# A change to a kernel

A Trainium2 kernel in raw Bass. Each change is traced through the code before it is run; then its result is given, and at the end why.

## The kernel

This version passes the check below. Parts that the changes do not touch are left out, as marked.

~~~python
from contextlib import ExitStack
import concourse.bass as bass
from concourse import mybir
ALU = mybir.AluOpType
ACT = mybir.ActivationFunctionType
F32 = mybir.dt.float32
BF16 = mybir.dt.bfloat16
I32 = mybir.dt.int32
AX = mybir.AxisListType
P = 128
U = 16
# ... lines 12 to 18 stand in the diff
class Chain:
    def __init__(self, eng, sem):
        self.eng, self.sem, self.n = eng, sem, 0
    def __call__(self, ins):
# ... lines 23 to 25 left out
def build(nc, x, src, dst, gnn_w, gnn_b, w_gat, att_src, att_dst, b_gat, ln_gamma, ln_beta,
          ew1, eb1, ew2, eb2, edges2, out):
    N, D = x.shape
    NB = -(-N // P)
    TAIL = N - (NB - 1) * P
    KD = D // P
    NE, _, HID = ew1.shape
    KH = HID // P
    HE = w_gat.shape[1]
    NH = HE // NE
    GW = HE + 2 * NH
# ... lines 37 to 43 stand in the diff
    PAIRS = NB // 2
    assert 4 * LAPS * U + sum(LAST) == C1 and max(LAST) <= U and len(LAST) <= 4 and 0 < REST1 <= C1
    assert E2 == P * COLS2 and COLS2 == 1024
    assert NB % 2 == 0 and N < 1 << SRC_BITS
    table = nc.dram_tensor("feature_table", (NB * P, D), F32).ap()
    gat_table = nc.dram_tensor("attention_table", (NB * P, GW), F32).ap()
# ... lines 50 to 56 stand in the diff
    with ExitStack() as ctx:
        def sb(name, shape, dt=F32):
            return ctx.enter_context(nc.sbuf_tensor(name, shape, dt))
# ... lines 60 to 73 left out
        ps = ctx.enter_context(nc.psum_tensor("ps", [P, 8, 512], F32))
        acc = sb("acc", [P, NB * D])
        iota = sb("iota", [P, P])
        ident = sb("ident", [P, P])
        lower = sb("lower", [P, P])
        ones = sb("ones", [P, P])
        zeros = sb("zeros", [P, P])
# ... lines 81 to 88 stand in the diff
        dinv = sb("dinv", [P, NB])
        onehot = sb("onehot", [P, 2, U, P])
        work = sb("work", [P, 2 * U * D])
        stats = sb("stats", [P, NB, 6])
        mv = sb("mv", [P, NB, 2])
        rstd = sb("rstd", [P, NB])
        eps = sb("eps", [P, 1])
        gw_sb = sb("gw_sb", [P, 3, KD, D])
# ... lines 97 to 130 left out
        s_c, s_iota = sem("constants_ready"), sem("iota_done")
        s_w = sem("weights_loaded")
        with nc.Block() as block:
            @block.gpsimd
            def _(pool):
# ... lines 136 to 143 left out
                nc.gpsimd.memset(lower[:], 1.0).then_inc(s_iota, 1)
# ... lines 145 to 147 left out
                nc.gpsimd.affine_select(out=lower[:], in_=lower[:], compare_op=ALU.is_gt, fill=0.0,
                                        base=0, pattern=[[1, P]], channel_multiplier=-1).then_inc(s_c, 1)
            @block.sync
            def _(sp):
                for i in range(3):
                    sp.dma_start(gw_sb[:, i], gnn_w[i].rearrange("(k p) n -> p k n", p=P)).then_inc(s_w, 16)
                    sp.dma_start(gb_sb[:, i], gnn_b[i].rearrange("(a n) -> a n", a=1).broadcast_to([P, D])).then_inc(s_w, 16)
                sp.dma_start(wg_sb[:, :, 0:HE], w_gat.rearrange("(k p) n -> p k n", p=P)).then_inc(s_w, 16)
                for i, v in enumerate((att_src.rearrange("h e -> (h e)"), att_dst.rearrange("h e -> (h e)"),
                                       b_gat, ln_gamma, ln_beta)):
                    sp.dma_start(row16[:, i], v.rearrange("(a n) -> a n", a=1).broadcast_to([P, HE])).then_inc(s_w, 16)
# ... lines 159 to 165 left out
        def make_hots(dve, rows, halves, lo16, hi16, s_made, s_free, loops, ahead, beside):
            lo, hi = hot_tiles(rows)
            dve.sem_inc(s_free, 2)
            per = halves // loops
            assert per * loops == halves and per % 2 == 0
            for c in range(loops):
                ahead(c)
                with dve.Fori(c * per // 2, (c + 1) * per // 2) as g:
                    for a in range(2):
                        dve.wait_ge(s_free, g * 2 + (a + 1))
# ... lines 176 to 178 left out
                        nc.vector.tensor_tensor(hi[a], iota_rep[0:rows, 0:NB],
                                                hi16[0:rows, at].unsqueeze(1).broadcast_to([rows, NB, U]),
                                                ALU.is_equal).then_inc(s_made, 1)
                        beside(g * 2 + a)
        def count_hots(pe, rows, halves, to, s_made, s_free, s_done):
            lo, hi = hot_tiles(rows)
            nc.tensor.matmul(to, ident[:], zeros[:, 0:NB], start=True, stop=False)
            with pe.Fori(0, halves // 2) as g:
                for a in range(2):
                    pe.wait_ge(s_made, g * 2 + (a + 1))
                    for k in range(U):
                        mm = nc.tensor.matmul(to, lo[a][:, :, k], hi[a][:, :, k], start=False, stop=False)
                    mm.then_inc(s_free, 1)
            nc.tensor.matmul(to, ident[:], zeros[:, 0:NB], start=False, stop=True).then_inc(s_done, 1)
# ... lines 193 to 214 left out
        def sort_keys(dve, link, keys, C, upper, bits, flips, t, s_turn, s_back, first=0):
# ... lines 216 to 251 left out
        def turn_keys(pe, keys, C, s_turn, s_back, first=0):
# ... lines 253 to 258 left out
            for k in range(7):
                for side, steps in ((0, k + 1), (1, depth)):
                    turned += 1
                    pe.wait_ge(s_turn, turned)
                    for j in range(C // P):
                        mm = nc.tensor.transpose(flat[side][:, j * P:(j + 1) * P], a[:, j * P:(j + 1) * P], ident[:])
# ... lines 265 to 267 left out
        class SecondGraph:
            def __init__(self):
                C = COLS2
                at = [P * U // 2, 0]
                def area(n, dt=F32, of=0):
                    home = (work[:], HG[:].rearrange("p b f -> p (b f)"))[of]
                    a = home[:, at[of]:at[of] + n]
                    at[of] += n
                    assert at[of] <= (2 * U * D, NB * GW)[of]
                    return a.bitcast(dt) if dt != F32 else a
# ... lines 278 to 291 left out
            def begin(self):
# ... lines 293 to 297 left out
            def on_sync(self, sp):
                sp.dma_start(self.dst_i, edges2[1].rearrange("(p c) -> p c", p=P)).then_inc(self.s_in, 16)
                sp.dma_start(self.src_i, edges2[0].rearrange("(p c) -> p c", p=P)).then_inc(self.s_in, 16)
                sp.dma_start(first_dram[0:E2].rearrange("(p a b) f -> p a (b f)", p=P, a=32),
                             zeros[:].unsqueeze(1).broadcast_to([P, 32, P])).then_inc(self.s_z, 16)
                sp.dma_start(run_dram[E2:E2 + P], zeros[:, 0:RW]).then_inc(self.s_z, 16)
            def on_tensor(self, pe):
# ... lines 305 to 307 left out
                nc.tensor.matmul(ps[:, 4, 0:1], self.down, self.one[5], start=True, stop=True).then_inc(self.s_shd, 1)
                pe.wait_ge(self.s_sh, 2)
                nc.tensor.matmul(ps[:, 4, 1:2], self.up, self.one[1], start=True, stop=True).then_inc(self.s_shd, 1)
                pe.wait_ge(self.s_cc, 1)
                nc.tensor.matmul(ps[:, 6, 0:NB], ones[:], self.cnt, start=True, stop=True)
                nc.tensor.matmul(ps[:, 6, NB:2 * NB], lower[:], self.cnt, start=True, stop=True).then_inc(self.s_pre, 1)
            def on_vector(self, dve):
                C = COLS2
                link = Chain(dve, self.s_d)
                dst_i, src_i, tmp_i, dst_f, firsts, column = (
                    self.dst_i, self.src_i, self.tmp_i, self.dst_f, self.firsts, self.column)
                lo16, hi16, down, up, t, dump = self.lo16, self.hi16, self.down, self.up, self.t, self.dump
                cnt, tot, incl, base, begin, has = self.cnt, self.tot, self.incl, self.base, self.first_of, self.has
# ... lines 321 to 340 left out
                for h in range(C // U):
# ... lines 342 to 346 left out
                    nc.vector.tensor_tensor(hi[h % 2], iota_rep[0:P, 0:NB],
                                            hi16[:, at].unsqueeze(1).broadcast_to([P, NB, U]),
                                            ALU.is_equal).then_inc(self.s_hot, 1)
# ... lines 350 to 364 left out
                prev, cont, nxt, nof, firstf, last, fixable, tt0, tt1, tt2, tt3, _ = self.one
# ... lines 366 to 382 left out
                dve.wait_ge(self.s_shd, 1)
# ... lines 384 to 388 left out
                dve.wait_ge(self.s_shd, 2)
# ... lines 390 to 436 left out
        def order_and_normalise(src_ap, dst_ap):
            at = [P * U // 2]
            def area(n, dt=F32):
                a = work[:, at[0]:at[0] + n]
                at[0] += n
                return a.bitcast(dt) if dt != F32 else a
            C, CK = C1, 2048
            PADDED = -(-C // (2 * U)) * 2 * U
            HALVES = PADDED // U
            assert HALVES == NB
            src_i = idx[0][:]
            dst_i, tmp_i, column = area(C, I32), area(C, I32), area(C)
            rises = dst_f = tmp_i.bitcast(F32)
            keep = keep1[:]
# ... lines 451 to 460 stand in the diff
            free = HG[:].rearrange("p b f -> p (b f)")
            upper = free[:, 0:CK // 2]
            lo16 = idx[1][:, 0:PADDED // 2].bitcast(BF16)
            hi16 = free[:, 0:PADDED // 2].bitcast(BF16)
            assert CK // 2 <= second.column_at and PADDED // 2 <= COLS2
            (s_pad, s_in, s_src, s_d, s_all, s_brk, s_turn, s_back, s_sorted, s_kept, s_keyed, s_hot, s_free, s_cnt, s_cc,
             s_pre, s_sh, s_shd, s_sq, s_z, s_col, s_d2, s_d3, s_st, s_ag, s_sqr, s_ready, s_tw) = (
# ... lines 468 to 478 left out
            with nc.Block() as block:
                @block.sync
                def _(sp):
                    sp.wait_ge(s_pad, 1)
                    most = P - 16
                    def edges(to, v, s_to):
                        for p0, p1 in ((0, most), (most, P - 1)):
                            sp.dma_start(to[p0:p1], v[p0 * C:p1 * C].rearrange("(p c) -> p c", c=C)).then_inc(s_to, 16)
                        sp.dma_start(to[P - 1:P, 0:REST1], v[(P - 1) * C:E1].rearrange("(p c) -> p c", p=1)).then_inc(s_to, 16)
# ... lines 488 to 519 left out
                def _(pe):
                    pe.wait_ge(s_all, 1)
                    nc.tensor.matmul(ps[:, 0, 0:1], ones[:], breaks, start=True, stop=True).then_inc(s_brk, 1)
# ... lines 523 to 526 left out
            with nc.Block() as block:
                @block.sync
                def _(sp):
                    def run():
                        sp.wait_ge(s_sorted, 1)
                        sp.dma_start(key_dram.rearrange("(p c) -> p c", p=P), sorted_in(keys, CK).bitcast(I32)).then_inc(s_kept, 16)
                        sp.wait_ge(s_kept, 16)
                        sp.dma_start(dst_i, key_dram[0:E1P].rearrange("(p c) -> p c", p=P)).then_inc(s_keyed, 16)
# ... lines 535 to 557 left out
            with nc.Block() as block:
                @block.sync
                def _(sp):
# ... lines 561 to 567 stand in the diff
                        end = (c + 1) * PER
                        for s, mine in zip(s_t0, (by_dve, by_act)):
                            sp.wait_ge(s, sum(b < end for b in mine))
# ... lines 571 to 577 stand in the diff
                    link = Chain(dve, s_d3)
                    link(nc.vector.tensor_scalar(tmp_i, dst_i, P - 1, None, ALU.bitwise_and))
                    nc.vector.memset(lo16[:, C:PADDED], float(NO_DST))
                    nc.vector.memset(hi16[:, C:PADDED], float(NO_DST))
# ... lines 582 to 584 left out
                    make_hots(dve, P, HALVES, lo16, hi16, s_hot, s_free, CHUNKS,
                              lambda c: dve.wait_ge(s_xc[c], 32 if c == CHUNKS - 1 else 16),
                              lambda b: nc.vector.bn_stats(stats[:, bass.ds(b, 1)].rearrange("p a s -> p (a s)"),
                                                           acc[:, bass.ds(b * D, D)]).then_inc(s_st, 1))
# ... lines 589 to 601 left out
                        nc.vector.tensor_scalar(acc[:, b * D:(b + 1) * D], acc[:, b * D:(b + 1) * D],
                                                rstd[:, b:b + 1], shift[:, b:b + 1], ALU.mult, ALU.add).then_inc(s_t0[0], 1)
                    nc.vector.memset(down, 0.0)
# ... lines 605 to 636 stand in the diff
                    link(nc.vector.tensor_copy(fix_at[:], tt0))
                    dve.wait_ge(s_pre, 1)
                    link(nc.vector.tensor_copy(tot, ps[:, 6, 0:NB]))
                    link(nc.vector.tensor_tensor_scan(incl, tot, tot, 0.0, ALU.add, ALU.max))
                    link(nc.vector.tensor_tensor(base, incl, tot, ALU.subtract))
                    link(nc.vector.tensor_tensor(begin, base, ps[:, 6, NB:2 * NB], ALU.add))
                    link(nc.vector.tensor_scalar(has, cnt, 1.0, None, ALU.min))
                    link(nc.vector.tensor_tensor(t, begin, cnt, ALU.add))
                    link(nc.vector.tensor_scalar(t, t, -float(E1P + 1), None, ALU.add))
                    link(nc.vector.tensor_tensor(t, t, has, ALU.mult))
                    link(nc.vector.tensor_scalar(t, t, float(E1P), None, ALU.add))
                    link(nc.vector.tensor_copy(take1[:], t))
                @block.tensor
                def _(pe):
                    count_hots(pe, P, HALVES, ps[:, 5, 0:NB], s_hot, s_free, s_cnt)
                    pe.wait_ge(s_cc, 1)
# ... lines 653 to 662 stand in the diff
                    nc.scalar.activation(rstd[:], mv[:, :, 1], ACT.Sqrt, bias=eps[:, 0:1]).then_inc(s_sqr, 1)
                    act.wait_ge(s_cc, 1)
                    nc.scalar.activation(dinv[:], cnt, ACT.Sqrt, bias=ones[:, 0:1]).then_inc(s_sq, 1)
# ... lines 666 to 672 left out
        rows_in = [acc[:, r * wide:(r + 1) * wide].rearrange("p (c f) -> p c f", f=D) for r in range(4)]
        outs = [acc[:, r * wide:(r + 1) * wide].rearrange("p (c f) -> p c f", f=D) for r in (4, 5)]
        outs += [work[:, r * wide:(r + 1) * wide].rearrange("p (c f) -> p c f", f=D) for r in range(2)]
        assert 6 * wide <= NB * D and U * D == 8 * 512
# ... lines 677 to 684 stand in the diff
        def turn_pair(n, r, s_from, s_free, s_to):
            nc.tensor.wait_ge(s_from, n + 1)
            nc.tensor.wait_ge(s_free, n + 1)
            for a in range(2):
                for k in range(KD):
                    mm = nc.tensor.transpose(ps[:, r, (a * KD + k) * P:(a * KD + k + 1) * P],
                                             zst[:, r, a, k * P:(k + 1) * P], ident[:])
            mm.then_inc(s_to, 1)
        s_row = [ctx.enter_context(nc.semaphore(f"rows_in{r}")) for r in range(4)]
        s_node = [ctx.enter_context(nc.semaphore(f"node_sums_in{r}")) for r in range(4)]
        s_fixin, s_fixo = ctx.enter_context(nc.semaphore("gnn_fix_rows_in")), ctx.enter_context(nc.semaphore("gnn_fix_rows_out"))
        def layer(l):
            last = l == 2
            if l == 0:
                second.begin()
            sums_out = outs[0:2] if l == 0 else outs
            S = len(sums_out)
            HELD = 8 if l == 0 else U
            FREE = HELD // 4
# ... lines 704 to 706 left out
            s_out = [sem(f"sums_out{r}" + n_) for r in range(S)]
            s_stg, s_tick, s_c, s_free = (sem(c + n_) for c in (
                "indices_staged", "pool_tick", "columns_summed", "four_copied"))
            s_carry, s_fixd = sem("carries" + n_), sem("fix_done" + n_)
            s_self = [sem(f"own_rows_in{r}" + n_) for r in range(4)]
            s_z, s_zp, s_zt, s_y, s_v, s_u, s_a, s_o = (sem(c + n_) for c in (
                "added", "transposed", "transposed_copied", "weighted", "biased", "activated", "pair_done", "pair_out"))
            s_xi = [sem(f"x_in{r}" + n_) for r in range(4)]
            s_xt = sem("x_tail_in" + n_)
            tails = [(4 * LAPS + j, j, LAPS, size, 4 * LAPS * U + sum(LAST[:j])) for j, size in enumerate(LAST)]
            groups = lambda size: -(-size // 4)
# ... lines 718 to 731 stand in the diff
                            act.wait_ge(s_c, begun + (4 * U + 2 + 4 * j + w - (size == LAST[-1] and j == groups(size) - 1)))
# ... lines 733 to 740 stand in the diff
                        for r in range(4):
                            copies_of(g * (4 * U) + r * U, r % S, g * (4 // S) + r // S, U)
                            put(g * 4 + (4 + r), r)
                    for r in range(4):
                        copies_of((LAPS - 1) * 4 * U + r * U, r % S, (LAPS - 1) * (4 // S) + r // S, U)
                    for m, r, uses, size, c in tails:
                        copies_of(c, m % S, m // S, size)
                    act.sem_inc(s_zt, 4)
                    act.sem_inc(s_u, 4)
                    def turned(n, r):
                        act.wait_ge(s_zp, n + 5)
                        act.wait_ge(s_y, n + 1)
                        nc.scalar.copy(flat2(zt[:, r]), ps[:, r]).then_inc(s_zt, 1)
# ... lines 754 to 756 left out
                    def keep(n, r):
# ... lines 758 to 763 left out
                    skewed(act, PAIRS, (0, turned), *([] if last else [(4, activate), (5, keep)]), period=4)
                @block.gpsimd
                def _(pool):
                    pool.sem_inc(s_c, 4 * U)
                    def gather(m, r):
                        pool.wait_ge(s_stg, m + 1)
# ... lines 770 to 800 stand in the diff
                        for b in (2 * n, 2 * n + 1):
                            nc.gpsimd.indirect_dma_start(
                                out=acc[:, b * D:(b + 1) * D], out_offset=None, in_=sums_dram,
                                in_offset=bass.IndirectOffsetOnAxis(ap=take1[:, b:b + 1], axis=0)).then_inc(s_node[n % 4], 16)
                @block.tensor
                def _(pe):
                    if l == 0:
                        second.on_tensor(pe)
# ... lines 809 to 815 stand in the diff
                        for a in range(2):
                            for k in range(KD):
                                mm = nc.tensor.transpose(ps[:, r, (a * KD + k) * P:(a * KD + k + 1) * P],
                                                         zst[:, r, a, k * P:(k + 1) * P], ident[:])
                        mm.then_inc(s_zp, 1)
                    def weigh(n, r):
                        pe.wait_ge(s_zt, n + 5)
                        pe.wait_ge(s_v, n + 1)
                        for a in range(2):
                            for k in range(KD):
                                mm = nc.tensor.matmul(ps[:, 4 + r, a * D:(a + 1) * D], zt[:, r, a, k * P:(k + 1) * P],
                                                      gw_sb[:, l, k], start=(k == 0), stop=(k == KD - 1),
                                                      skip_group_check=True)
                        mm.then_inc(s_y, 1)
# ... lines 830 to 838 stand in the diff
                            if k % HELD_BY == 0:
                                for j in range(k // 4, min(k + HELD_BY, size + 3) // 4):
                                    before_it = held_by[j % FREE]
# ... lines 842 to 859 stand in the diff
                        dve.wait_ge(s_zp, n + 1)
                        dve.wait_ge(s_node[r], n * 8 + (node_base[r] + 32 - 8 * r))
                        dve.wait_ge(s_self[r], n * 4 + (16 - 4 * r))
                        nc.vector.tensor_tensor(flat2(zst[:, r]), acc[:, bass.ds(n * 2 * D, 2 * D)], flat2(selfs[:, r]),
                                                ALU.add).then_inc(s_z, 1)
# ... lines 865 to 872 left out
                    def keep(n, r):
# ... lines 874 to 879 left out
                    def moments_of(n, r):
                        dve.wait_ge(s_a, n + 5)
                        for a in range(2):
                            b = n * 2 + a
                            nc.vector.bn_stats(stats[:, bass.ds(b, 1)].rearrange("p a s -> p (a s)"),
                                               acc[:, bass.ds(b * D, D)])
                    skewed(dve, PAIRS, (0, add), (3, bias), *([(4, keep), (5, moments_of)] if last else []), period=4)
                @block.sync
                def _(sp):
                    if l == 0:
                        second.on_sync(sp)
                    for r in range(S):
# ... lines 892 to 905 stand in the diff
                            hold(sp, s_z, n - 3)
                        sp.dma_start(selfs[:, r], table[bass.ds(n * 2 * P, 2 * P)].rearrange("(a p) f -> p a f", p=P)).then_inc(s_self[r], 16)
                    def load_x(n, r):
# ... lines 909 to 916 left out
                        sp.dma_start(xin[:, r], x[bass.ds(n * 2 * P, 2 * P)].rearrange("(a p) f -> p a f", p=P)).then_inc(s_xi[r], 16)
                    def store(n, r):
                        hold(sp, s_a, n + 5)
                        sp.dma_start(dest[bass.ds(n * 2 * P, 2 * P)].rearrange("(a p) f -> p a f", p=P),
                                     acc[:, bass.ds(n * 2 * D, 2 * D)].rearrange("p (a f) -> p a f", a=2)).then_inc(s_o, 16)
                    if last:
                        for r in range(S):
                            sp.wait_ge(s_out[r], chunks_out[r])
                    skewed(sp, PAIRS, (0, own), *([(1, load_x)] if last else []), (9, store), period=4)
                    sp.wait_ge(s_o, 16 * PAIRS)
                    if l == 0:
                        sp.wait_ge(second.s_z, 32)
# ... lines 929 to 946 left out
        with nc.Block() as block:
# ... lines 948 to 974 left out
            def _(pool):
                for n in range(PAIRS):
                    pool.wait_ge(s_hc, n + 3)
                    for b in (2 * n, 2 * n + 1):
                        nc.gpsimd.indirect_dma_start(
                            out=first_dram, out_offset=bass.IndirectOffsetOnAxis(ap=put_at[:, b:b + 1], axis=0),
                            in_=HG[:, b, CH:GW], in_offset=None).then_inc(s_put, 16)
                pool.wait_ge(s_put, 16 * NB)
            @block.scalar
            def _(act):
# ... lines 985 to 987 left out
                def turned(n, r):
# ... lines 989 to 991 left out
                    nc.scalar.copy(flat2(zt[:, r]), ps[:, r]).then_inc(s_xt, 1)
                skewed(act, PAIRS, (0, turned))
            @block.tensor
            def _(pe):
# ... lines 996 to 998 left out
                def heads(n, r):
                    pe.wait_ge(s_xt, n + 3)
                    pe.wait_ge(s_hc, n + 1)
                    for a in range(2):
                        for k in range(KD):
                            mm = nc.tensor.matmul(ps[:, 2 + r, a * GW:(a + 1) * GW], zt[:, r, a, k * P:(k + 1) * P],
                                                  wg_sb[:, k], start=(k == 0), stop=(k == KD - 1), skip_group_check=True)
                    mm.then_inc(s_h, 1)
                skewed(pe, PAIRS, (2, heads), (0, lambda n, r: turn_pair(n, r, s_xn, s_xt, s_xp)))
            @block.sync
            def _(sp):
# ... lines 1010 to 1014 left out
                sp.dma_start(b2.rearrange("p e n -> p (e n)"), eb2.rearrange("(a e) n -> a (e n)", a=1).broadcast_to([P, NE * D])).then_inc(s_ew, 16)
                def store(n, r):
                    hold(sp, s_xt, n + 3)
                    sp.dma_start(xnt_dram[bass.ds(n * 2, 2)].rearrange("a p f -> p a f"), zt[:, r]).then_inc(s_xo[r], 16)
# ... lines 1019 to 1026 left out
        CC = P
        NC = COLS2 // CC
        at = [0]
        def area(*shape):
            n = 1
            for d in shape:
                n *= d
            a = acc[:, at[0]:at[0] + n]
            at[0] += n
            names = "abcd"[:len(shape)]
            return a.rearrange(f"p ({' '.join(names)}) -> p {' '.join(names)}", **dict(zip(names[1:], shape[1:])))
# ... lines 1038 to 1045 left out
        tails = area(3, CH)
        ends_m, ends_s = area(P + 1), area(P + 1)
        ends_e, ends_x, ends_t = area(2, P), area(P), area(P)
        fix, fixed = stats_flat[:, 0:RW], stats_flat[:, RW:2 * RW]
# ... lines 1050 to 1053 left out
        SPANS = ((0, 6), (6, 17), (17, 32), (32, PAIRS))
# ... lines 1055 to 1077 left out
        both = free[:, o:o + 2 * NB * NH].rearrange("p (w b h) -> p w b h", w=2, b=NB)
# ... lines 1079 to 1098 left out
        s_out = [sem(f"chunk_out{r}") for r in range(2)]
# ... lines 1100 to 1108 left out
        s_tail, s_tailt, s_ende, s_endt, s_fixd, s_fixe, s_fixo = (sem(c) for c in (
            "tails_ready", "tails_turned", "ends_scores", "ends_exps", "ends_turned", "fix_scores", "fix_exps"))
        s_end2, s_fixed = sem("ends_to_turn"), sem("fix_done")
        s_c = sem("edge_chain")
# ... lines 1113 to 1118 left out
        with nc.Block() as block:
            @block.gpsimd
            def _(pool):
                nc.gpsimd.indirect_dma_start(
                    out=first_lead, out_offset=None, in_=gat_table,
                    in_offset=bass.IndirectOffsetOnAxis(ap=lead[:, 0:1], axis=0)).then_inc(s_lead, 16)
                for i in range(NC):
                    if i >= 2:
                        pool.wait_ge(s_took, i - 1)
                    for c in range(CC):
                        nc.gpsimd.indirect_dma_start(
                            out=rows[:, i % 2, c], out_offset=None, in_=gat_table,
                            in_offset=bass.IndirectOffsetOnAxis(ap=idx[1][:, i * CC + c:i * CC + c + 1], axis=0),
# ... lines 1132 to 1134 left out
                nc.gpsimd.indirect_dma_start(
                    out=fix, out_offset=None, in_=run_dram,
                    in_offset=bass.IndirectOffsetOnAxis(ap=lead[:, 1:2], axis=0)).then_inc(s_fixrow, 16)
# ... lines 1138 to 1142 left out
                for b in range(NB):
                    nc.gpsimd.indirect_dma_start(
                        out=node_rows[:, b], out_offset=None, in_=run_dram,
                        in_offset=bass.IndirectOffsetOnAxis(ap=take_at[:, b:b + 1], axis=0)).then_inc(s_node[group_of(b // 2)], 16)
# ... lines 1147 to 1190 left out
            def _(pe):
                def down(g, x):
                    pe.wait_ge(s_gl, g * NE + (x + 3))
                    pe.wait_ge(s_yc, g * NE + (x + 1))
                    for a in range(2):
                        to = ps[:, 4 + x % 2, a * D:(a + 1) * D]
                        for m in range(KH):
                            mm = nc.tensor.matmul(to, hid[:, x % 2, m, a * P:(a + 1) * P], w2[:, x, m],
                                                  start=(m == 0), stop=(m == KH - 1), skip_group_check=True)
                    mm.then_inc(s_dn, 1)
                def body(g, r, uses, before_last=lambda: None):
                    pe.wait_ge(s_xt[r], uses * 16)
                    for x in range(NE):
                        pe.wait_ge(s_gl, g * NE + (x + 1))
                        for m in range(KH):
                            for k in range(KD):
                                mm = nc.tensor.matmul(
# ... lines 1208 to 1218 left out
                def turn_tails():
                    pe.wait_ge(s_tail, 1)
                    for j in range(3):
                        mm = nc.tensor.transpose(ps[0:CH, 6, j * P:(j + 1) * P], tails[:, j], ident[:])
# ... lines 1223 to 1550 left out
~~~

## The check

Each version is built for the chip and then run in the instruction-level simulator with its race detector on. The run must end, and the outputs must be finite and agree with the reference within bounds. A version can fail by a data race, a semaphore race, a deadlock, NaN or inf, wrong values, a read of memory that it has not written, or a refusal by the build. The simulator fills memory that was never written with NaN and refuses most reads of bytes that still belong to an earlier tile.

## Change 1, to the kernel above

~~~diff
--- before.py
+++ after.py
@@ -12,7 +12,7 @@
 SRC_BITS = 14
 NO_DST = 255
 LAPS = 24
-LAST = (16, 8, 3)
+LAST = (16, 8, 4)
 BIG = -3.0e38
 KEY_BASE = 1 << 30
 EPS = 1e-5
@@ -37,7 +37,8 @@
     RW = HE + 2 * NH
     CH = HE + NH
     E1, E2 = src.shape[0], edges2.shape[1]
-    C1 = -(-E1 // P)
+    H1 = -(-E1 // (2 * P))
+    C1 = 2 * H1
     E1P = P * C1
     REST1 = E1 - (P - 1) * C1
     COLS2 = E2 // P
@@ -50,7 +51,7 @@
     x1_dram = nc.dram_tensor("x_after_gnn", (NB * P, D), F32).ap()
     xnt_dram = nc.dram_tensor("x_normed_t", (NB, P, KD * P), F32).ap()
     key_dram = nc.dram_tensor("sorted_keys", (P * 2048,), I32).ap()
-    sums_dram = nc.dram_tensor("running_features_of_edges", (E1P + 2 * P, D), F32).ap()
+    sums_dram = nc.dram_tensor("running_features_of_edges", (E1P + 3 * P, D), F32).ap()
     first_dram = nc.dram_tensor("target_scores_at_first_edges", (E2 + NB * P, NH), F32).ap()
     run_dram = nc.dram_tensor("running_sums_of_edges", (E2 + P, RW), F32).ap()
     y_dram = nc.dram_tensor("expert_rows", (NB * P, NE, D), F32).ap()
@@ -81,8 +82,8 @@
         part = sb("partition_number", [P, 1])
         idx = [sb("idx1", [P, C1], I32), sb("idx2", [P, COLS2], I32)]
         keep1 = sb("keep_within_node", [P, C1])
-        carry_from = sb("carry_from_partition", [P, P])
-        fix_at = sb("row_of_leading_run", [P, 1], I32)
+        carry_from = sb("carry_from_run_to_run", [P, 2, 2, P])
+        fix_at = sb("rows_of_leading_runs", [P, 2], I32)
         take1 = sb("last_edge_of_gnn_node", [P, NB], I32)
         staged = sb("staged_indices", [P, 4, U], I32)
         unsorted_i = sb("unsorted_flag", [P, 1], I32)
@@ -451,10 +452,11 @@
             follow_i = area(1, I32)
             pi, bits_i = area(1, I32), area(8, I32)
             bits, flips, t2 = area(8), area(8), area(2)
-            down, up, heads = area(P), area(P), area(P)
+            down, up, heads, lower_or_same = area(P), area(P), [area(P), area(P)], area(P)
             cnt, tot, incl, base, begin, has, t, shift = (area(NB) for _ in range(8))
-            one = [area(1) for _ in range(11)]
-            prev, cont, nxt, nof, firstf, last, fixable, tt0, tt1, breaks, whole = one
+            prev, cont, nxt, nof, firstf, last, fixable, tt0, tt1, whole = (area(2) for _ in range(10))
+            breaks = area(1)
+            by_run = lambda v: v.rearrange("p (h c) -> p h c", h=2)
             assert at[0] <= second.dump_at
             spare = onehot[:].rearrange("p a u m -> p (a u m)")
             keys = [spare[:, j * CK:(j + 1) * CK] for j in range(2)]
@@ -561,7 +563,7 @@
                     for c in range(1, CHUNKS):
                         load_x(sp, c)
                     sp.dma_start(acc[0:TAIL, (NB - 1) * D:NB * D], x[(NB - 1) * P:N]).then_inc(s_xc[CHUNKS - 1], 16)
-                    for j in range(2):
+                    for j in range(3):
                         sp.dma_start(sums_dram[E1P + j * P:E1P + (j + 1) * P].rearrange("p (a f) -> p a f", f=P),
                                      zeros[:].unsqueeze(1).broadcast_to([P, D // P, P])).then_inc(s_z, 16)
                     for c in range(CHUNKS):
@@ -571,7 +573,7 @@
                         at = slice(c * PER * P, (c + 1) * PER * P)
                         sp.dma_start(table[at].rearrange("(b p) f -> p b f", p=P),
                                      acc[:, c * PER * D:(c + 1) * PER * D].rearrange("p (b f) -> p b f", f=D)).then_inc(s_tw, 16)
-                    sp.wait_ge(s_z, 32)
+                    sp.wait_ge(s_z, 48)
                     sp.wait_ge(s_tw, 16 * CHUNKS)
                 @block.vector
                 def _(dve):
@@ -605,32 +607,45 @@
                     link(nc.vector.memset(up, 0.0))
                     nc.vector.tensor_copy(down[:, 1:P], ident[:, 0:P - 1])
                     nc.vector.tensor_copy(up[:, 0:P - 1], ident[:, 1:P])
+                    nc.vector.tensor_tensor(lower_or_same, lower[:], ident[:], ALU.add)
                     link(nc.vector.tensor_copy(dst_f, dst_i))
-                    nc.vector.tensor_copy(heads, dst_f[:, 0:1].broadcast_to([P, P]))
-                    nc.vector.tensor_copy(begin[:, 0:1], dst_f[:, 0:1])
-                    nc.vector.tensor_copy(begin[:, 1:2], dst_f[:, C - 1:C])
-                    nc.vector.tensor_scalar(last, dst_f[:, C - 1:C], 1.0, None, ALU.add)
-                    nc.vector.memset(keep[:, 0:1], 0.0)
-                    link(nc.vector.tensor_tensor(keep[:, 1:C], dst_f[:, 1:C], dst_f[:, 0:C - 1], ALU.is_equal))
+                    node, kept, number = by_run(dst_f), by_run(keep), by_run(column)
+                    first_node, last_node = begin[:, 0:2], begin[:, 2:4]
+                    for h in range(2):
+                        nc.vector.tensor_copy(heads[h], node[:, h, 0:1].broadcast_to([P, P]))
+                        nc.vector.tensor_copy(first_node[:, h:h + 1], node[:, h, 0:1])
+                        nc.vector.tensor_copy(last_node[:, h:h + 1], node[:, h, H1 - 1:H1])
+                        nc.vector.tensor_scalar(last[:, h:h + 1], node[:, h, H1 - 1:H1], 1.0, None, ALU.add)
+                        nc.vector.memset(kept[:, h, 0:1], 0.0)
+                    link(nc.vector.tensor_tensor(kept[:, :, 1:H1], node[:, :, 1:H1], node[:, :, 0:H1 - 1], ALU.is_equal))
                     dve.sem_inc(s_sh, 1)
-                    link(nc.vector.tensor_reduce(nof, keep[:, 1:C], AX.X, ALU.min))
-                    link(nc.vector.scalar_tensor_tensor(dst_f[:, 1:C], keep[:, 1:C], 2.0 * C, column[:, 1:C],
+                    link(nc.vector.tensor_reduce(nof, kept[:, :, 1:H1], AX.X, ALU.min))
+                    link(nc.vector.scalar_tensor_tensor(node[:, :, 1:H1], kept[:, :, 1:H1], 2.0 * C, number[:, :, 1:H1],
                                                         ALU.mult, ALU.add))
-                    link(nc.vector.tensor_reduce(firstf, dst_f[:, 1:C], AX.X, ALU.min))
-                    nc.vector.tensor_scalar(tt0, firstf, -1.0, float(C - 1), ALU.add, ALU.min)
+                    link(nc.vector.tensor_reduce(firstf, node[:, :, 1:H1], AX.X, ALU.min))
+                    for h in range(2):
+                        nc.vector.tensor_scalar(tt0[:, h:h + 1], firstf[:, h:h + 1], -1.0, float((h + 1) * H1 - 1),
+                                                ALU.add, ALU.min)
                     dve.wait_ge(s_shd, 1)
-                    link(nc.vector.tensor_copy(prev, ps[:, 4, 0:1]))
-                    link(nc.vector.scalar_tensor_tensor(carry_from[:], ps[:, 3, 0:P], begin[:, 1:2], lower[:], ALU.is_equal, ALU.mult))
+                    nc.vector.tensor_copy(prev[:, 1:2], last[:, 0:1])
+                    link(nc.vector.tensor_copy(prev[:, 0:1], ps[:, 4, 0:1]))
+                    for of in range(2):
+                        for to in range(2):
+                            earlier = lower_or_same if (of, to) == (0, 1) else lower[:]
+                            nc.vector.scalar_tensor_tensor(carry_from[:, of, to], ps[:, 3, to * P:(to + 1) * P],
+                                                           last_node[:, of:of + 1], earlier, ALU.is_equal, ALU.mult)
                     link(nc.vector.tensor_scalar(tt1, prev, -1.0, None, ALU.add))
-                    link(nc.vector.tensor_tensor(cont, begin[:, 0:1], tt1, ALU.is_equal))
+                    link(nc.vector.tensor_tensor(cont, first_node, tt1, ALU.is_equal))
                     dve.sem_inc(s_sh, 1)
+                    nc.vector.tensor_copy(nxt[:, 0:1], cont[:, 1:2])
                     dve.wait_ge(s_shd, 2)
-                    link(nc.vector.tensor_copy(nxt, ps[:, 4, 1:2]))
+                    link(nc.vector.tensor_copy(nxt[:, 1:2], ps[:, 4, 1:2]))
                     link(nc.vector.tensor_tensor(whole, nof, nxt, ALU.mult))
                     link(nc.vector.tensor_scalar(whole, whole, -1.0, 1.0, ALU.mult, ALU.add))
                     link(nc.vector.tensor_tensor(fixable, cont, whole, ALU.mult))
-                    link(nc.vector.scalar_tensor_tensor(tt0, part[:], float(C), tt0, ALU.mult, ALU.add))
-                    link(nc.vector.tensor_scalar(tt1, part[:], float(E1P + P), None, ALU.add))
+                    link(nc.vector.scalar_tensor_tensor(tt0, part[:].broadcast_to([P, 2]), float(C), tt0, ALU.mult, ALU.add))
+                    nc.vector.tensor_scalar(tt1[:, 0:1], part[:], float(E1P + P), None, ALU.add)
+                    link(nc.vector.tensor_scalar(tt1[:, 1:2], part[:], float(E1P + 2 * P), None, ALU.add))
                     link(nc.vector.tensor_tensor(tt0, tt0, tt1, ALU.subtract))
                     link(nc.vector.tensor_tensor(tt0, tt0, fixable, ALU.mult))
                     link(nc.vector.tensor_tensor(tt0, tt0, tt1, ALU.add))
@@ -653,10 +668,11 @@
                     nc.tensor.matmul(ps[:, 6, 0:NB], ones[:], cnt, start=True, stop=True)
                     nc.tensor.matmul(ps[:, 6, NB:2 * NB], lower[:], cnt, start=True, stop=True).then_inc(s_pre, 1)
                     pe.wait_ge(s_sh, 1)
-                    nc.tensor.transpose(ps[:, 3, 0:P], heads, ident[:])
-                    nc.tensor.matmul(ps[:, 4, 0:1], down, last, start=True, stop=True).then_inc(s_shd, 1)
+                    for h in range(2):
+                        nc.tensor.transpose(ps[:, 3, h * P:(h + 1) * P], heads[h], ident[:])
+                    nc.tensor.matmul(ps[:, 4, 0:1], down, last[:, 1:2], start=True, stop=True).then_inc(s_shd, 1)
                     pe.wait_ge(s_sh, 2)
-                    nc.tensor.matmul(ps[:, 4, 1:2], up, cont, start=True, stop=True).then_inc(s_shd, 1)
+                    nc.tensor.matmul(ps[:, 4, 1:2], up, cont[:, 0:1], start=True, stop=True).then_inc(s_shd, 1)
                 @block.scalar
                 def _(act):
                     act.wait_ge(s_ag, 1)
@@ -677,8 +693,12 @@
         state = [ps[:, k // 2, (k % 2) * D:(k % 2 + 1) * D] for k in range(U)]
         spare = onehot[:].rearrange("p a u m -> p (a u m)")
         selfs = spare[:, 0:4 * 2 * D].rearrange("p (r a f) -> p r a f", r=4, a=2)
-        fix, fixed = spare[:, 8 * D:9 * D], spare[:, 9 * D:10 * D]
-        sums_rows = sums_dram[0:E1P].rearrange("(p c) f -> p c f", p=P)
+        fix, fixed = spare[:, 8 * D:10 * D], spare[:, 10 * D:12 * D]
+        sums_rows = sums_dram[0:E1P].rearrange("(p h c) f -> p h c f", p=P, h=2)
+        W = U // 2
+        sources = idx[0][:].rearrange("p (h c) -> p h c", h=2)
+        keeps = keep1[:].rearrange("p (h c) -> p h c", h=2)
+        assert all(size % 4 == 0 for size in LAST)
         pairs4 = [work[:, j * 8 * D:(j + 1) * 8 * D].rearrange("p (r a f) -> p r a f", r=4, a=2) for j in range(4)]
         zst, zt = (work[:, (j + 6) * 4 * D:(j + 7) * 4 * D].rearrange("p (r a f) -> p r a f", r=2, a=2) for j in range(2))
         flat2 = lambda v: v.rearrange("p a f -> p (a f)")
@@ -718,14 +738,14 @@
             copies = 4 * 4 * LAPS + sum(groups(size) for size in LAST)
             row_base = [l * 16 * (U * LAPS + sum(t[3] for t in tails if t[1] == r)) for r in range(4)]
             node_base = [l * 32 * len(range(r, PAIRS, 4)) for r in range(4)]
-            final = sums_out[tails[-1][0] % S][:, LAST[-1] - 1]
+            finals = [sums_out[tails[-1][0] % S][:, (h + 1) * LAST[-1] // 2 - 1] for h in range(2)]
             chunks_out = [16 * (1 + len(range(r, 4 * LAPS + len(LAST), S))) for r in range(S)]
             with nc.Block() as block:
                 @block.scalar
                 def _(act):
                     act.sem_inc(s_free, FREE)
                     def put(m, r):
-                        nc.scalar.copy(staged[:, r], idx[0][:, bass.ds(m * U, U)]).then_inc(s_stg, 1)
+                        nc.scalar.copy(staged[:, r].rearrange("p (h c) -> p h c", h=2), sources[:, :, bass.ds(m * W, W)]).then_inc(s_stg, 1)
                     def copies_of(begun, slot, uses, size):
                         for j in range(groups(size)):
                             w = min(4, size - 4 * j)
@@ -733,8 +753,9 @@
                             if j == 0:
                                 act.wait_ge(s_out[slot], uses * 16 + 16)
                             b = 2 * (j % FREE)
-                            nc.scalar.copy(sums_out[slot][:, 4 * j:4 * j + w].rearrange("p c f -> p (c f)"),
-                                           ps[:, b:b + 2].rearrange("p a f -> p (a f)")[:, 0:w * D]).then_inc(s_free, 1)
+                            to = sums_out[slot][:, 0:size].rearrange("p (h c) f -> p c h f", h=2)
+                            nc.scalar.copy(to[:, 2 * j:2 * j + 2],
+                                           ps[:, b:b + 2].rearrange("p c (h f) -> p c h f", h=2)).then_inc(s_free, 1)
                     for m in range(4):
                         put(m, m)
                     with act.Fori(0, LAPS - 1) as g:
@@ -770,31 +791,35 @@
                         pool.sem_inc(s_tick, 1)
                         pool.wait_ge(s_c, m * U + (U + 1))
                         pool.sem_inc(s_tick, 1)
-                        for k in range(U):
-                            nc.gpsimd.indirect_dma_start(
-                                out=rows_in[r][:, k], out_offset=None, in_=table,
-                                in_offset=bass.IndirectOffsetOnAxis(ap=staged[:, r, k:k + 1], axis=0),
-                            ).then_inc(s_row[r], 16)
+                        for j in range(W):
+                            for k in (j, W + j):
+                                nc.gpsimd.indirect_dma_start(
+                                    out=rows_in[r][:, k], out_offset=None, in_=table,
+                                    in_offset=bass.IndirectOffsetOnAxis(ap=staged[:, r, k:k + 1], axis=0),
+                                ).then_inc(s_row[r], 16)
                     with pool.Fori(0, LAPS) as g:
                         for r in range(4):
                             gather(g * 4 + r, r)
                     for m, r, uses, size, c in tails:
                         pool.wait_ge(s_c, m * U + (U + 1))
-                        for k in range(size):
-                            nc.gpsimd.indirect_dma_start(
-                                out=rows_in[r][:, k], out_offset=None, in_=table,
-                                in_offset=bass.IndirectOffsetOnAxis(ap=idx[0][:, c + k:c + k + 1], axis=0),
-                            ).then_inc(s_row[r], 16)
+                        for j in range(size // 2):
+                            for h in range(2):
+                                nc.gpsimd.indirect_dma_start(
+                                    out=rows_in[r][:, h * size // 2 + j], out_offset=None, in_=table,
+                                    in_offset=bass.IndirectOffsetOnAxis(ap=sources[:, h, c // 2 + j:c // 2 + j + 1], axis=0),
+                                ).then_inc(s_row[r], 16)
                     for r in range(S):
                         pool.wait_ge(s_out[r], chunks_out[r])
-                    nc.gpsimd.indirect_dma_start(
-                        out=fix, out_offset=None, in_=sums_dram,
-                        in_offset=bass.IndirectOffsetOnAxis(ap=fix_at[:, 0:1], axis=0)).then_inc(s_fixin, 16)
+                    for h in range(2):
+                        nc.gpsimd.indirect_dma_start(
+                            out=fix[:, h * D:(h + 1) * D], out_offset=None, in_=sums_dram,
+                            in_offset=bass.IndirectOffsetOnAxis(ap=fix_at[:, h:h + 1], axis=0)).then_inc(s_fixin, 16)
                     pool.wait_ge(s_fixd, 1)
-                    nc.gpsimd.indirect_dma_start(
-                        out=sums_dram, out_offset=bass.IndirectOffsetOnAxis(ap=fix_at[:, 0:1], axis=0),
-                        in_=fixed, in_offset=None).then_inc(s_fixo, 16)
-                    pool.wait_ge(s_fixo, 16 * (l + 1))
+                    for h in range(2):
+                        nc.gpsimd.indirect_dma_start(
+                            out=sums_dram, out_offset=bass.IndirectOffsetOnAxis(ap=fix_at[:, h:h + 1], axis=0),
+                            in_=fixed[:, h * D:(h + 1) * D], in_offset=None).then_inc(s_fixo, 16)
+                    pool.wait_ge(s_fixo, 32 * (l + 1))
                     for n in range(PAIRS):
                         if n >= 4:
                             pool.wait_ge(s_node[n % 4], node_base[n % 4] + 32 * (n // 4))
@@ -809,7 +834,11 @@
                     pe.sem_inc(s_zp, 4)
                     pe.sem_inc(s_y, 4)
                     pe.wait_ge(s_free, FREE + copies)
-                    nc.tensor.matmul(ps[:, 0, 0:D], carry_from[:], final, start=True, stop=True).then_inc(s_carry, 1)
+                    for to in range(2):
+                        for of in range(2):
+                            mm = nc.tensor.matmul(ps[:, 0, to * D:(to + 1) * D], carry_from[:, of, to], finals[of],
+                                                  start=(of == 0), stop=(of == 1), skip_group_check=True)
+                    mm.then_inc(s_carry, 1)
                     def turn(n, r):
                         pe.wait_ge(s_z, n + 1)
                         pe.wait_ge(s_zt, n + 1)
@@ -830,9 +859,9 @@
                     skewed(pe, PAIRS, (2, weigh), (0, turn), period=4)
                 @block.vector
                 def _(dve):
-                    nc.vector.memset(state[HELD - 1], 0.0).then_inc(s_c, 1)
+                    nc.vector.memset(ps[:, HELD // 2 - 1], 0.0).then_inc(s_c, 1)
                     between = second.on_vector(dve) if l == 0 else iter(())
-                    before, begun, held_by = HELD - 1, 0, [0] * FREE
+                    before, begun, held_by = HELD, 0, [0] * FREE
                     for m, r, uses, size, c in [(m, m % 4, m // 4, U, m * U) for m in range(4 * LAPS)] + tails:
                         dve.wait_ge(s_row[r], uses * (16 * U) + (row_base[r] + 16 * size))
                         for k in range(size):
@@ -842,18 +871,20 @@
                                     begun += 1
                                     held_by[j % FREE] = begun
                                 dve.wait_ge(s_free, FREE + before_it)
-                            dve.wait_ge(s_c, 4 * U + c + k + 1)
+                            j, h = k // 2, k % 2
+                            dve.wait_ge(s_c, 4 * U + max(c + k, 1))
                             nc.vector.scalar_tensor_tensor(
-                                state[k % HELD], state[(k - 1) % HELD if k else before], keep1[:, c + k:c + k + 1], rows_in[r][:, k],
+                                state[k % HELD], state[(k if k >= 2 else before + k) - 2 & HELD - 1],
+                                keeps[:, h, c // 2 + j:c // 2 + j + 1], rows_in[r][:, h * size // 2 + j],
                                 ALU.mult, ALU.add).then_inc(s_c, 1)
                             if k % 4 == 3:
                                 next(between, None)
-                        before = (size - 1) % HELD
+                        before = size
                     for _ in between:
                         pass
                     dve.wait_ge(s_carry, 1)
-                    dve.wait_ge(s_fixin, 16 * (l + 1))
-                    nc.vector.tensor_tensor(fixed, ps[:, 0, 0:D], fix, ALU.add).then_inc(s_fixd, 1)
+                    dve.wait_ge(s_fixin, 32 * (l + 1))
+                    nc.vector.tensor_tensor(fixed, ps[:, 0], fix, ALU.add).then_inc(s_fixd, 1)
                     dve.sem_inc(s_v, 4)
                     dve.sem_inc(s_a, 4)
                     def add(n, r):
@@ -892,14 +923,15 @@
                         sp.sem_inc(s_out[r], 16)
                     def out_chunk(slot, size, c, done):
                         hold(sp, s_free, done)
-                        sp.dma_start(sums_rows[:, bass.ds(c, size)], sums_out[slot][:, 0:size]).then_inc(s_out[slot], 16)
+                        sp.dma_start(sums_rows[:, :, bass.ds(c, size // 2)],
+                                     sums_out[slot][:, 0:size].rearrange("p (h c) f -> p h c f", h=2)).then_inc(s_out[slot], 16)
                     with sp.Fori(0, LAPS) as g:
                         for r in range(4):
-                            out_chunk(r % S, U, g * (4 * U) + r * U, g * 16 + (r * 4 + 4 + FREE))
+                            out_chunk(r % S, U, g * (4 * W) + r * W, g * 16 + (r * 4 + 4 + FREE))
                     done = FREE + 16 * LAPS
                     for m, r, uses, size, c in tails:
                         done += groups(size)
-                        out_chunk(m % S, size, c, done)
+                        out_chunk(m % S, size, c // 2, done)
                     dest = x1_dram if last else table
                     def own(n, r):
                         if not (isinstance(n, int) and n < 4):
~~~

### Trace

1. Hunks in order.
- `LAST` becomes (16, 8, 4); `C1 = 2 * H1`; `sums_dram` gains P rows.
- `carry_from` becomes [P, 2, 2, P], `fix_at` [P, 2].
- `work` areas: two `heads`, new `lower_or_same`, ten scalars two wide.
- Three zero DMAs on `s_z`, wait 48.
- VectorE run logic per half; four unlinked writes of `carry_from`; new unlinked writes into `prev`, `nxt`, `tt1`.
- TensorE: two transposes into bank 3, sliced operands for bank 4.
- `fix`/`fixed` two D wide; views `sources`, `keeps`, `sums_rows`; `finals`.
- ScalarE `put` and copies in half layout.
- Gathers interleaved; two fix gathers and scatters; `s_fixo` 32(l+1).
- Four carry matmuls into bank 0.
- Scan: memset of a whole bank, two interleaved chains, `s_c` wait lowered.
- Final add over `ps[:, 0]`; `out_chunk` in half layout.

2. Sizes. `U * D == 8 * 512` gives D = 256. The old assert gives C1 = 1536 + 27 = 1563; the new needs 1564, so H1 = 782. E1 is not printed. With ceil(E1/128) = 1563, E1 lies in (199936, 200064], E1/256 in (781, 781.5], so H1 = 782 and the assert holds. PADDED = 49·32 = 1568, HALVES = 98, the same as for 1563. REST1 = E1 − 198628 lies in 1309..1436, inside (0, 1564]. The `dump_at` assert grows by about 270 elements; `dump_at` is left out.

3. Column coverage. Chunk m reads `m*W..m*W+7` of each half: 96 chunks cover 0..767. Tails have c = 1536, 1552, 1560, so c//2 = 768, 776, 780 with 8, 4, 2 columns, ending at 782. `h * size // 2 + j` parses as (h·size)//2 + j, matching `put`'s layout k = h·8 + j. `s_row` still receives 16·size per chunk.

4. State chain. `(k if k >= 2 else before + k) - 2 & HELD - 1` parses as (x − 2) & (HELD − 1). With l = 0, HELD = 8: first chunk k = 0 reads state[6], k = 1 state[7], both in bank 3, which `memset(ps[:, 3])` zeroes. For l > 0: state[14], state[15], bank 7. After a chunk of 16, k = 0 reads 14 & 7 = 6, written by k = 14. After the tail of 8, k = 0 reads state[6], written by that tail's k = 6. Each half follows its own predecessor.

5. Scan waits. `s_c` starts at 64 from the pool, the memset makes 65, column i makes 66 + i. Column i waits for 64 + max(i, 1). Column 0 and 1 wait for 65: memset done. Column 2 waits for 66: column 0 done, its source. Column 1563 waits for 1627: column 1561 done. The read-after-write is closed on every trip. Columns i and i+1 may overlap in one bank, but on one engine and disjoint columns.

6. Copies against the scan. Group j copies banks b, b+1; state[4j'+2c+h] sits in bank 2j'+c, half h, which is the `p c (h f)` view. The ScalarE wait is begun + 66 + 4j + w − flag. Without the flag, group end e = begun+4j+3 needs 66 + e + 1, so column e+1 is done. Column e+2 now reads state[e], in bank b+1. Can VectorE read that bank while ScalarE copies it? Column e+2 is released at `s_c` ≥ 64 + e + 2 = 66 + e, and ScalarE only at 67 + e, when column e+1 completes. Nothing makes ScalarE wait for column e+2 to complete.

7. Numbers for the first group: e = 3, ScalarE waits for `s_c` ≥ 70. Memset 65, columns 0..4 give 66..70. Column 5 (k = 5) reads state[3], bank 1, second half, and raises `s_c` to 71. The copy reads `ps[:, 0:2]`, banks 0 and 1, all 128 partitions. In the old chain only column 4 read back into the group (state[3]), and 70 was exactly the count that kept the copy behind it. In the new chain columns 4 and 5 both read bank 1 (state[2], state[3]), so the count that would separate them is 71; line 732 is unchanged context and still gives 70. Column 5's other waits do not help: the `s_free` wait concerns the earlier holder of group 1's banks, not the copy of group 0. The Trainium skill, page "PSUM — Partial Sum Buffer", states that two engines on one bank × quadrant at once raise a collision error, a ScalarE read against a VectorE read included, whatever the columns. The accesses are unordered.

8. Middle and last trips. Chunk 50, j = 3, l = 0: begun = 800, wait 800 + 66 + 12 + 4 = 882, column 816 done. Column 817 (next chunk, k = 1) reads state[7], bank 3, while the copy reads banks 2–3. Same gap. The very last group: size 4, wait 1560 + 66 + 4 − 1 = 1629 = 66 + 1563, reachable, no successor. Only m = 98 has size 4, so the flag fires once; no deadlock there. Lines 839–841 are partly left out (`HELD_BY`), and govern only write-after-read on the banks.

9. Earlier phase, `carry_from`. The four writes read bank 3 after `s_shd` ≥ 1, which the matmul after both transposes raises; matmuls complete in program order. The old write was linked; the new are followed by `link(tensor_scalar(tt1, ...))`. Do those reads finish before anything else touches bank 3? TensorE does not write bank 3 again in that block. `lower_or_same` is written before several links. `carry_from` is read in a later block.

10. Unlinked VectorE neighbours. `prev[:, 1:2]` is followed by the linked `prev[:, 0:1]` before `tt1` reads `prev`. `nxt[:, 0:1]` reads `cont` after its link and is followed by a linked copy. `tt1[:, 0:1]` is rewritten after `cont`'s link and followed by a linked write. `Chain.__call__` is left out; each case has the write, link, read shape. TensorE's second matmul writes bank 4 after `s_sh` = 2, which follows the linked read of `ps[:, 4, 0:1]`.

11. Carry and fix. Matmul order per `to`: start, then accumulate, and the group `to = 0` ends before `to = 1` starts, so clearing the bank's bits harms nothing. `finals` are indices 1 and 3, the last column of each half. The wait `FREE + copies` has copies = 384 + 4 + 2 + 1 = 391, unchanged. `s_fixin` and `s_fixo` both gain 32 per layer. Dummy rows E1P+P+p and E1P+2P+p lie in the three zeroed blocks; 48 matches three DMAs. `fixed` ends at 12·256 = 3072 of 4096 in `spare`.

12. Weighing. Shapes, counts and values trace consistently, and no deadlock appears. The fault is the gap of steps 6–8: column e+2 on VectorE reads the PSUM bank that ScalarE is copying, with no semaphore between them, first at column 5 against the copy of group 0 in layer 0, and again on every group but the last. The forecast is a PSUM bank conflict reported as a data race.

Verdict before the run: it fails with a data race (chance of passing: 24 in 100).

### Result

The version failed with a data race.

~~~text
PsumBankConflict: PSUM bank conflict (core 0): Activation READ(ps) and the earlier DVE READ(ps) both use PSUM bank 1, partitions 0-31, and nothing orders them: the earlier instruction is DVE instruction #442 and engine Activation is only synchronized with DVE instructions through #441.
Prior Instruction I-3399 : DVE TensorScalarPtr wait:S[columns_summed_l0]>=69 out=[dt.float32@ps_set+1280:[[4096, 128], [1, 256]]] in=[dt.float32@ps_set+768:[[4096, 128], [1, 256]], dt.float32@keep_within_node_set+784:[[1564, 128], [1, 1]], dt.float32@acc_set+2560:[[25088, 128], [1, 256]]] op0=AluOpType.mult reverse0=False op1=AluOpType.add reverse1=False apply_transpose=False is_tensor_scalar_addr=False is_scalar_tensor_tensor=True is_tensor_tensor_scan=False negate_second_output=False  update:S[columns_summed_l0]++1
Current Instruction I-1953 : ACT TensorCopy wait:S[sums_out0_l0]>=R[Activation_tmp_1950] out=[dt.float32@acc_set+16384:[[25088, 128], [256, 2], [2048, 2], [1, 256]]] in=[dt.float32@ps_set:[[4096, 128], [1, 1024]]]  update:S[four_copied_l0]++1
~~~

## Trying a fix

Steps 6 to 8 found it: DVE #442 is column 5 (wait 69, input `ps`+768, bank 1), and the copy I-1953 is ordered only through #441, column 4. Its `s_c` wait must count one more column; the last group, without successors, must subtract two.

~~~diff
--- before.py
+++ after.py
@@ -750,5 +750,5 @@
                         for j in range(groups(size)):
                             w = min(4, size - 4 * j)
-                            act.wait_ge(s_c, begun + (4 * U + 2 + 4 * j + w - (size == LAST[-1] and j == groups(size) - 1)))
+                            act.wait_ge(s_c, begun + (4 * U + 3 + 4 * j + w - 2 * (size == LAST[-1] and j == groups(size) - 1)))
                             if j == 0:
                                 act.wait_ge(s_out[slot], uses * 16 + 16)
~~~

Group 0 now waits for 71, so column 5 is complete; the last group still waits for 1629, the final count, and the group before it for 1627. The new risk is a deadlock if column e+2 needed the copy waiting on it; columns e+1 and e+2 share the next group's banks, and the old wait already required column e+1. Faults later in the layer, in the carry or the fix, could still show. Chance of passing: 85 in 100.

The patched version passed the check.

The pass confirms that the patched wait orders each ScalarE copy behind the last column that reads its banks, and that the deadlock feared in the forecast does not arise; the patched version was not run on a chip. It cures the fault and gives up the overlap of a copy with column e+2. Making column e+2 wait on `s_free` for the copy would order the pair the other way round; that was not run. The carry and fix hunks passed only together with the rest, not alone.

## Why change 1 failed

Two engines must not use one PSUM bank × quadrant at once, and a read against a read counts. The rule comes from the message and from the Trainium skill, page "PSUM — Partial Sum Buffer".

Before the change the state went back one column, so a group had one outside reader and the count covered it.

A chip would be harmed when the reads overlap: that page reports a collision error and mostly wrong read data.

The trace in hindsight. Steps 6 and 7 decided it, and the run bore out their forecast.

Step 8 is wrong in one detail: lines 839–841 are printed in full, and only the definition of `HELD_BY` is left out. Step 1 counts only the added term when it says that `sums_dram` gains P rows; by the C1 of step 2, `E1P` grows by P too, so it gains 2P.

Step 2 inferred C1 = 1564 and H1 = 782 without E1 and without `dump_at`. The message's row of 1564 and offset 784 = 782 + 2 confirm both sizes.

Step 8 and the try's deadlock argument rested in part on the unprinted `HELD_BY`, and step 10 on the unprinted body of `Chain.__call__`. The patched version keeps those lines and passes, so the check found no fault there. The recurrence on later groups in steps 8 and 12 follows from the arithmetic; the failing run reported only one pair.

To carry over. When a change makes a VectorE recurrence in PSUM read further back, recount which later instructions still read each bank. Check that each of them is ordered before or after the other engine's copy of that bank, since read against read by two engines on one bank × quadrant is a conflict when nothing orders them.
